# A change to a kernel

A Trainium2 kernel in Tile for eight cores. Each change is traced through the code before it is run; then its result is given, and at the end why.

## The inputs

From the reference program:

~~~python
kernel_name = 'mk_sandwich_d1_jaxref_r8_2bfc5d'
~~~

The reference program's inputs, by name, type and shape, before any split over the cores:

~~~text
L0_attn_x: bfloat16 [8, 512, 128]
L0_attn_wq: bfloat16 [1, 128, 128]
L0_attn_wk: bfloat16 [1, 128, 128]
L0_attn_wv: bfloat16 [1, 128, 128]
L0_attn_wo: bfloat16 [1, 128, 128]
L0_ffn_g1: bfloat16 [128]
L0_ffn_g2: bfloat16 [128]
L0_ffn_w_down: bfloat16 [128, 64]
L0_ffn_wq: bfloat16 [64, 64]
L0_ffn_wk: bfloat16 [64, 64]
L0_ffn_wv: bfloat16 [64, 64]
L0_ffn_w_up: bfloat16 [64, 128]
L0_ffn_router_w: bfloat16 [128, 8]
L0_ffn_w1: bfloat16 [8, 128, 256]
L0_ffn_w2: bfloat16 [8, 256, 128]
L0_ffn_w3: bfloat16 [8, 128, 256]
~~~

## The kernel

This version passes the check below.

~~~python
import numpy as np
import ml_dtypes
from concourse import mybir
F32 = mybir.dt.float32
F16 = mybir.dt.float16
BF = mybir.dt.bfloat16
AF = mybir.ActivationFunctionType
ALU = mybir.AluOpType
AX = mybir.AxisListType
EPS = 1e-5
def input_shard_spec():
    return {"L0_attn_x": (("core_a", "core_b", "hbm"), None, None)}
def _tables():
    f32 = np.float32
    pos = np.arange(512, dtype=f32)
    fr = np.power(f32(10000.0), -np.arange(64, dtype=f32) / f32(64)).astype(f32)
    ang = (pos[None, :] * fr[:, None]).astype(f32)
    c, s = np.cos(ang), np.sin(ang)
    m = f32(128.0 ** -0.5)
    ropeA = np.stack([np.concatenate([c, c], 0) * m, np.concatenate([-s, s], 0) * m], 1)
    inv = (f32(1.0) / np.power(f32(10000.0), np.arange(0, 4, 2, dtype=f32) / f32(4))).astype(f32)
    a2 = (pos[None, :] * inv[:, None]).astype(f32)
    ropeB = np.zeros((128, 2, 512), f32)
    for f in range(2):
        ropeB[:64, f] = np.cos(a2[f])[None]
        ropeB[64:, f] = np.sin(a2[f])[None]
    ropeB *= f32(0.5 ** 0.5)
    ident = np.eye(128, dtype=f32)
    i = np.arange(128)
    h = i % 64
    j64 = np.arange(64)
    r = i % 32
    I2 = (h[:, None] == j64[None, :]).astype(f32)
    maskA = np.where(i[None, :] <= i[:, None], 0.0, -1e30)
    maskR = np.where(j64[None, :] <= h[:, None], 0.0, -1e30)
    maskE = np.where(j64[None, :] >= h[:, None], 0.0, -1e30)
    cols = np.zeros((128, 10), f32)
    for s in range(2):
        cols[:, s] = ((r < 24) & ((r % 8) // 4 == s)) | (r == 24 + s)
        cols[:, 2 + s] = i // 64 == s
    cols[:, 4] = -1.0 * ((r >= 8) & (r < 16))
    cols[:, 5] = -1.0 * ((r >= 16) & (r < 24)) + ((r == 24) | (r == 25))
    cols[:, 6] = (r == 24) | (r == 25)
    cols[:, 7] = EPS
    cols[:, 8] = EPS * EPS
    cols[:, 9] = np.e
    sel8 = np.zeros((128, 8, 128), f32)
    for e in range(8):
        sel8[e, e, :] = 1.0
    c16 = np.concatenate([ident, I2, ropeA.reshape(128, -1)], 1).astype(np.float16)
    cb = np.concatenate([maskA, maskR, maskE], 1).astype(ml_dtypes.bfloat16)
    c32 = np.concatenate([cols, ident, ropeB.reshape(128, -1)], 1).astype(f32)
    return c16, cb, c32, sel8[:8].reshape(8, -1).astype(np.float16)
def kernel(tc, ins, outs):
    nc = tc.nc
    out = outs[0]
    c16n, cbn, c32n, sel8n = [np.ascontiguousarray(a) for a in _tables()]
    c16d = nc.inline_tensor(c16n, name="c16tab")
    cbd = nc.inline_tensor(cbn, name="cbtab")
    c32d = nc.inline_tensor(c32n, name="c32tab")
    sel8d = nc.inline_tensor(sel8n, name="sel8tab")
    x = ins["L0_attn_x"]
    with (
        tc.sbuf_pool(name="sb", bufs=1) as sb,
        tc.sbuf_pool(name="wk", bufs=3) as wk,
        tc.psum_pool(name="ps", bufs=1) as ps,
    ):
        def S(shape, dt, name):
            return sb.tile(shape, dt, name=name)
        def W(shape, dt, name):
            return wk.tile(shape, dt, name=name)
        def rs():
            return ps.tile([128, 512], F32, name="rs", tag="rs", bufs=3)
        def es():
            return ps.tile([128, 512], F32, name="es", tag="es", bufs=3)
        def mm(shape, dt=F32):
            return ps.tile(shape, dt, name="mt", tag="mt", bufs=2)
        nc.scalar.preload_act_table_set("natural_log_exp_and_others")
        x_sb = S([128, 4, 128], BF, "x_sb")
        c16 = S([128, c16n.shape[1]], F16, "c16")
        c32 = S([128, c32n.shape[1]], F32, "c32")
        cb = S([128, 256], BF, "cb")
        sel8 = S([8, 8, 128], F16, "sel8")
        wA = S([128, 4, 128], BF, "wA")
        wAs = S([128, 2, 128], BF, "wAs")
        wB = S([128, 2, 64], BF, "wB")
        wv = S([64, 64], BF, "wv")
        wd = S([128, 2, 64], BF, "wd")
        gb = S([128, 2], BF, "gb")
        wup = S([64, 128], BF, "wup")
        rw = S([128, 8], BF, "rw")
        w1 = S([128, 8, 256], BF, "w1")
        w3 = S([128, 8, 256], BF, "w3")
        w2 = S([128, 8, 2, 128], BF, "w2")
        nc.sync.dma_start(out=x_sb[:], in_=x[0].rearrange("(t p) d -> p t d", p=128))
        nc.scalar.dma_start(out=c32[:, 0:138], in_=c32d[:, 0:138])
        nc.sync.dma_start(out=c16[:], in_=c16d[:, :])
        nc.scalar.dma_start(out=wA[:, 0, :], in_=ins["L0_attn_wq"][0])
        nc.sync.dma_start(out=wA[:, 1, :], in_=ins["L0_attn_wk"][0])
        nc.scalar.dma_start(out=wA[:, 2, :], in_=ins["L0_attn_wv"][0])
        nc.sync.dma_start(out=wA[:, 3, :], in_=ins["L0_attn_wo"][0])
        nc.sync.dma_start(out=cb[:], in_=cbd[:, :])
        nc.sync.dma_start(out=gb[:, 0:1], in_=ins["L0_ffn_g1"].rearrange("(p o) -> p o", o=1))
        nc.sync.dma_start(out=wd[:, 0, :], in_=ins["L0_ffn_w_down"][:, :])
        nc.gpsimd.dma_start(out=c32[:, 138:], in_=c32d[:, 138:])
        for n, nm in enumerate(("L0_ffn_wq", "L0_ffn_wk")):
            nc.gpsimd.dma_start(out=wB[0:64, n, :], in_=ins[nm][:, :])
            nc.gpsimd.dma_start(out=wB[64:128, n, :], in_=ins[nm][:, :])
        nc.sync.dma_start(out=wv[:], in_=ins["L0_ffn_wv"][:, :])
        nc.sync.dma_start(out=wup[:], in_=ins["L0_ffn_w_up"][:, :])
        nc.sync.dma_start(out=gb[:, 1:2], in_=ins["L0_ffn_g2"].rearrange("(p o) -> p o", o=1))
        nc.sync.dma_start(out=rw[:], in_=ins["L0_ffn_router_w"][:, :])
        nc.sync.dma_start(out=sel8[:], in_=sel8d[:, :].rearrange("p (e j) -> p e j", e=8))
        nc.sync.dma_start(out=w1[:], in_=ins["L0_ffn_w1"].rearrange("e d f -> d e f"))
        nc.sync.dma_start(out=w3[:], in_=ins["L0_ffn_w3"].rearrange("e d f -> d e f"))
        nc.sync.dma_start(out=w2[:], in_=ins["L0_ffn_w2"].rearrange("e (c f) d -> f e c d", f=128))
        id16 = c16[:, 0:128]
        I2 = c16[:, 128:192]
        ropeA = c16[:, 192:1216].rearrange("p (k t) -> p k t", k=2)
        slotm = c32[:, 0:2]
        halfm = c32[:, 2:4]
        lomq, lomk, onesk = c32[:, 4:5], c32[:, 5:6], c32[:, 6:7]
        epsb, eps2b = c32[:, 7:8], c32[:, 8:9]
        id32 = c32[:, 10:138]
        ropeB = c32[:, 138:1162].rearrange("p (f t) -> p f t", f=2)
        maskA, maskR, maskE = cb[:, 0:128], cb[:, 128:192], cb[:, 192:256]
        WB = S([128, 2, 16, 4, 8], F16, "WB")
        tw = S([128, 2, 32, 4], F16, "tw")
        NM = S([128, 4, 2, 2, 128], F16, "NM")
        vp = S([128, 8, 8, 10], F16, "vp")
        zero = S([128, 256], BF, "zero")
        nc.gpsimd.memset(WB[:], 0.0)
        nc.gpsimd.memset(tw[:], 0.0)
        nc.gpsimd.memset(NM[:], 0.0)
        nc.gpsimd.memset(vp[:], 0.0)
        nc.gpsimd.memset(vp[0:64, :, :, 4:5], 1.0)
        nc.gpsimd.memset(vp[64:128, :, :, 9:10], 1.0)
        nc.gpsimd.memset(zero[:], 0.0)
        g32 = S([128, 2], F32, "g32")
        def rsqrt(dst, src, n, scale=1.0, bias=None):
            l = W([128, n], F32, "lnv")
            nc.scalar.activation(l[:], src, AF.Ln, bias=bias if bias is not None else epsb, scale=scale)
            nc.scalar.activation(dst, l[:], AF.Exp, scale=-0.5)
        stA = S([128, 4, 6], F32, "stA")
        mvA = S([128, 4, 2], F32, "mvA")
        rA = S([128, 4], F32, "rA")
        hA = S([128, 4, 128], F16, "hA")
        hAT = S([128, 512], F16, "hAT")
        for t in range(4):
            nc.vector.bn_stats(stA[:, t, :], x_sb[:, t, :])
            nc.vector.bn_aggr(mvA[:, t, :], stA[:, t, :])
        rsqrt(rA[:], mvA[:, :, 1], 4)
        pt = mm([128, 4, 128], F16)
        for t in range(4):
            nc.vector.tensor_scalar(hA[:, t, :], x_sb[:, t, :], mvA[:, t, 0:1], rA[:, t:t + 1], op0=ALU.subtract, op1=ALU.mult)
            nc.tensor.transpose(pt[:, t, :], hA[:, t, :], id16)
        nc.vector.tensor_copy(wAs[:, :, 0:64], wA[:, 0:2, 64:128])
        nc.vector.tensor_copy(wAs[:, :, 64:128], wA[:, 0:2, 0:64])
        nc.scalar.copy(hAT[:, 0:256], pt[:, 0:2, :].rearrange("p a b -> p (a b)"))
        nc.scalar.copy(hAT[:, 256:512], pt[:, 2:4, :].rearrange("p a b -> p (a b)"))
        pw = mm([128, 128])
        wvT = S([128, 128], BF, "wvT")
        nc.tensor.matmul(pw[:], lhsT=wA[:, 2, :], rhs=id16, start=True, stop=True)
        nc.scalar.copy(wvT[:], pw[:])
        pw2 = mm([128, 128])
        wvo = S([128, 128], F16, "wvo")
        wst = S([128, 6], F32, "wst")
        wmv = S([128, 2], F32, "wmv")
        nc.tensor.matmul(pw2[:], lhsT=wvT[:], rhs=wA[:, 3, :], start=True, stop=True)
        nc.vector.bn_stats(wst[:], pw2[:])
        nc.vector.bn_aggr(wmv[:], wst[:])
        nc.vector.tensor_scalar(wvo[:], pw2[:], wmv[:, 0:1], None, op0=ALU.subtract)
        qkr = S([128, 2, 512], F16, "qkr")
        vA = S([128, 4, 128], F16, "vA")
        for hf in range(2):
            cols = slice(256 * hf, 256 * hf + 256)
            for n in (1, 0):
                p = es()
                for k, w in enumerate((wA, wAs)):
                    nc.tensor.matmul(p[:, 256 * k:256 * k + 256], lhsT=w[:, n, :], rhs=hAT[:, cols], start=True, stop=True)
                tt = W([128, 2, 256], F16, "ropet")
                nc.vector.tensor_tensor(tt[:], p[:].rearrange("p (k t) -> p k t", k=2), ropeA[:, :, cols], ALU.mult)
                nc.vector.tensor_tensor(qkr[:, n, cols], tt[:, 0, :], tt[:, 1, :], ALU.add)
        pv = mm([128, 4, 128])
        for t in range(4):
            nc.tensor.matmul(pv[:, t, :], lhsT=hAT[:, 128 * t:128 * t + 128], rhs=wvo[:], start=True, stop=True)
        nc.scalar.copy(vA[:], pv[:])
        nc.gpsimd.tensor_copy(wd[:, 1, :], wd[:, 0, :])
        nc.gpsimd.tensor_copy(g32[:], gb[:])
        for f in range(2):
            src = wB[:].rearrange("p n (h d) -> p (n h) d", d=4)
            nc.gpsimd.tensor_copy(tw[0:64, f, :, 2 * f:2 * f + 2], src[0:64, :, 2 * f:2 * f + 2])
            nc.gpsimd.tensor_scalar_mul(tw[64:128, f, :, 2 * f:2 * f + 1], src[64:128, :, 2 * f + 1:2 * f + 2], -1.0)
            nc.gpsimd.tensor_copy(tw[64:128, f, :, 2 * f + 1:2 * f + 2], src[64:128, :, 2 * f:2 * f + 1])
            nc.gpsimd.tensor_copy(WB[:, f, :, 0:3, :], tw[:, f].rearrange("p (a s) d -> p a (s d)", s=2).unsqueeze(2).to_broadcast([128, 16, 3, 8]))
        x1 = S([128, 4, 128], F32, "x1")
        z = S([128, 4, 128], F32, "z")
        smA = S([128, 4], F32, "smA")
        es2 = S([128, 4], F32, "es2")
        rr = S([128, 4], F32, "rr")
        PA = [None] * 4
        TA = (3, 2, 1, 0)
        for t in TA:
            N = 128 * (t + 1)
            s = rs()
            nc.tensor.matmul(s[:, :N], lhsT=qkr[:, 0, 128 * t:128 * t + 128], rhs=qkr[:, 1, 0:N], start=True, stop=False)
            nc.tensor.matmul(s[:, N - 128:N], lhsT=id16, rhs=maskA, start=False, stop=True)
            nm = W([128, 1], F32, "nmA")
            nc.vector.tensor_reduce(nm[:], s[:, :N], axis=AX.X, op=ALU.max, negate=True)
            PA[t] = S([128, N], F16, f"PA{t}")
            nc.scalar.activation(PA[t][:], s[:, :N], AF.Exp, bias=nm[:], accum_out=smA[:, t:t + 1])
        rps = {}
        for t in TA:
            N = 128 * (t + 1)
            pT = mm([128, 512], F16)
            for j in range(t + 1):
                nc.tensor.transpose(pT[:, 128 * j:128 * j + 128], PA[t][:, 128 * j:128 * j + 128], id16)
            PTa = W([128, 512], F16, "PTa")
            nc.vector.tensor_copy(PTa[:, :N], pT[:, :N])
            r = es() if t else rs()
            rps[t] = r
            for j in range(t + 1):
                nc.tensor.matmul(r[:, 0:128], lhsT=PTa[:, 128 * j:128 * j + 128], rhs=vA[:, j, :], start=(j == 0), stop=(j == t))
            st = W([128, 6], F32, "st")
            mv = W([128, 2], F32, "mv")
            nc.vector.bn_stats(st[:], r[:, 0:128])
            nc.vector.bn_aggr(mv[:], st[:])
            nc.vector.tensor_scalar(es2[:, t:t + 1], smA[:, t:t + 1], EPS, smA[:, t:t + 1], op0=ALU.mult, op1=ALU.mult)
            rsqrt(rr[:, t:t + 1], mv[:, 1:2], 1, bias=es2[:, t:t + 1])
            nc.vector.scalar_tensor_tensor(x1[:, t, :], r[:, 0:128], rr[:, t:t + 1], x_sb[:, t, :], op0=ALU.mult, op1=ALU.add)
        stB = S([128, 4, 6], F32, "stB")
        mvB = S([128, 4, 2], F32, "mvB")
        rz = S([128, 4], F32, "rz")
        rh = S([128, 4], F32, "rh")
        hB = S([128, 4, 128], F16, "hB")
        hT = S([128, 512], F16, "hBT")
        for t in TA:
            nc.vector.bn_stats(stB[:, t, :], x1[:, t, :])
            nc.vector.bn_aggr(mvB[:, t, :], stB[:, t, :])
        rsqrt(rh[:], mvB[:, :, 1], 4, scale=1.0 + EPS, bias=eps2b)
        rsqrt(rz[:], mvB[:, :, 1], 4)
        pt = mm([128, 4, 128], F16)
        for t in range(4):
            nc.vector.tensor_scalar(hB[:, t, :], x1[:, t, :], mvB[:, t, 0:1], rh[:, t:t + 1], op0=ALU.subtract, op1=ALU.mult)
            nc.tensor.transpose(pt[:, t, :], hB[:, t, :], id16)
        nc.scalar.activation(hT[:], pt[:].rearrange("p a b -> p (a b)"), AF.Copy, scale=g32[:, 0:1])
        for t in range(4):
            nc.gpsimd.tensor_scalar(z[:, t, :], x1[:, t, :], mvB[:, t, 0:1], rz[:, t:t + 1], op0=ALU.subtract, op1=ALU.mult)
        pc = mm([128, 512])
        nc.tensor.matmul(pc[:], lhsT=wd[:].rearrange("p a b -> p (a b)"), rhs=hT[:], start=True, stop=True)
        cs = S([128, 2, 512], F16, "cs")
        for f in range(2):
            nc.vector.tensor_tensor(cs[:, f, :], pc[:], ropeB[:, f, :], ALU.mult)
        cv = S([64, 512], F16, "cv")
        nc.scalar.copy(cv[:], pc[0:64, :])
        qf = S([128, 2, 512], F16, "qf")
        kf = S([128, 2, 512], F16, "kf")
        qm = S([128, 2, 8, 2, 64], F16, "qm")
        km = S([128, 2, 8, 2, 64], F16, "km")
        for T in range(2):
            for n in (1, 0):
                p = es() if n else rs()
                for f in range(2):
                    nc.tensor.matmul(p[:], lhsT=WB[:, f, 8 * n + 4 * T:8 * n + 4 * T + 4].rearrange("p g r c -> p (g r c)"), rhs=cs[:, f, :], start=(f == 0), stop=(f == 1))
                hi = W([128, 512], F16, "hi")
                if n:
                    nc.scalar.activation(hi[:], p[:], AF.Identity, bias=onesk)
                    nc.vector.scalar_tensor_tensor(kf[:, T, :], hi[:], lomk, p[:], op0=ALU.mult, op1=ALU.add)
                else:
                    nc.scalar.copy(hi[:], p[:])
                    nc.vector.scalar_tensor_tensor(qf[:, T, :], hi[:], lomq, p[:], op0=ALU.mult, op1=ALU.add)
            for s in range(2):
                nc.vector.tensor_scalar(qm[:, T, :, s, :], qf[:, T, :].rearrange("p (u i) -> p u i", u=8), slotm[:, s:s + 1], None, op0=ALU.mult)
            for s in range(2):
                nc.gpsimd.tensor_scalar(km[:, T, :, s, :], kf[:, T, :].rearrange("p (u i) -> p u i", u=8), slotm[:, s:s + 1], None, op0=ALU.mult)
        pvb = mm([128, 8, 8, 4])
        wvs = wv[:].rearrange("p (a s d) -> p a s d", s=2, d=4)
        for u in range(8):
            for s in range(2):
                nc.tensor.matmul(pvb[64 * s:64 * s + 64, u].rearrange("p a d -> p (a d)"), lhsT=cv[:, 64 * u:64 * u + 64], rhs=wvs[:, :, s, :], start=True, stop=True)
        for s in range(2):
            r0 = 64 * s
            nc.scalar.copy(vp[r0:r0 + 64, :, :, 5 * s:5 * s + 4], pvb[r0:r0 + 64])
        nmr = S([128, 4, 2, 2, 4], F32, "nmr")
        PW = [128 * (2 * t + 1) + 64 for t in range(4)]
        PT = [S([128, 4, 2, PW[t]], F16, f"PT{t}") for t in range(4)]
        res = S([128, 4, 128], F32, "res")
        tT = S([128, 512], F16, "tT")
        gT = S([8, 512], F16, "gT")
        def row_jobs(t, Ts):
            jobs = []
            per = []
            for ub in range(2):
                per.append([(T, ub) for T in Ts])
            if t == 0:
                per = [per[0] + per[1]]
            for segs in per:
                for g in range(4):
                    jobs.append(("row", t, g, segs))
            return jobs
        def exp_jobs(t, Ts):
            jobs = []
            order = (2, 3, 0, 1)
            if t == 0:
                return [("exp", t, g, [(T, u) for T in Ts for u in range(2)]) for g in order]
            cut = {1: [(0, 4)], 2: [(0, 3), (3, 6)], 3: [(0, 4), (4, 8)]}[t]
            for T in Ts:
                for a, b in cut:
                    for g in order:
                        jobs.append(("exp", t, g, [(T, u) for u in range(a, b)]))
            return jobs
        def emit(jobs):
            st = []
            for kind, t, g, segs in jobs:
                pl, c = [], 0
                for T, u in segs:
                    n = 64 * (2 * t + u + 1) if kind == "row" else (64 if u == 2 * t + 1 else 128)
                    pl.append((T, u, c, n))
                    c += n
                st.append((kind, t, g, pl, c, rs() if kind == "row" else es()))
            for i in range(max(len(s[3]) for s in st)):
                for kind, t, g, pl, c, bank in st:
                    if i >= len(pl):
                        continue
                    T, u, c0, n = pl[i]
                    R = slice(32 * g, 32 * g + 32)
                    if kind == "row":
                        nc.tensor.matmul(bank[:, c0:c0 + n], lhsT=qm[R, T, 2 * t + u].rearrange("p s i -> p (s i)"), rhs=kf[R, T, 0:n], start=(i == 0), stop=False, skip_group_check=True)
                    else:
                        nc.tensor.matmul(bank[:, c0:c0 + n], lhsT=km[R, T, u].rearrange("p s i -> p (s i)"), rhs=qf[R, T, 128 * t + 128 - n:128 * t + 128], start=(i == 0), stop=(i == len(pl) - 1 and u < 2 * t), skip_group_check=True)
            for kind, t, g, pl, c, bank in st:
                for T, u, c0, n in pl:
                    if kind == "row":
                        nc.tensor.matmul(bank[:, c0 + n - 64:c0 + n], lhsT=id16, rhs=maskR, start=False, stop=((T, u, c0, n) == pl[-1]), skip_group_check=True)
                    elif u >= 2 * t:
                        nc.tensor.matmul(bank[:, c0:c0 + 64], lhsT=id16, rhs=maskE, start=False, stop=((T, u, c0, n) == pl[-1]), skip_group_check=True)
            for kind, t, g, pl, c, bank in st:
                if kind == "row":
                    for ub in range(2):
                        ss = [s for s in pl if s[1] == ub]
                        if not ss:
                            continue
                        c0, n, k = ss[0][2], ss[0][3], len(ss)
                        T0 = ss[0][0]
                        nc.vector.tensor_reduce(nmr[:, t, T0:T0 + k, ub, g], bank[:, c0:c0 + k * n].rearrange("p (k n) -> p k n", k=k), axis=AX.X, op=ALU.max, negate=True)
                else:
                    T, u = pl[0][0], pl[0][1]
                    if t == 0:
                        o = PT[t][:, g].rearrange("p a b -> p (a b)")
                    else:
                        o = PT[t][:, g, T, 128 * u:128 * u + c]
                    nc.scalar.activation(o, bank[:, 0:c], AF.Exp)
        def run(rows, exps):
            rows, exps = list(rows), list(exps)
            nb = max((len(rows) + 1) // 2, (len(exps) + 1) // 2)
            ir = ie = 0
            for b in range(nb):
                jr = -(-len(rows) * (b + 1) // nb)
                je = -(-len(exps) * (b + 1) // nb)
                emit(rows[ir:jr] + exps[ie:je])
                ir, ie = jr, je
        def nm_phase(t, Ts):
            T0, k = Ts[0], len(Ts)
            o = NM[:, t, T0:T0 + k].rearrange("p a u (g r) -> p (a u) g r", g=4)[:, :, :, 24:26]
            nc.vector.tensor_tensor(o, nmr[:, t, T0:T0 + k].rearrange("p a u g -> p (a u) g").unsqueeze(3).to_broadcast([128, 2 * k, 4, 2]),
                                    halfm.unsqueeze(1).unsqueeze(1).to_broadcast([128, 2 * k, 4, 2]), ALU.mult)
            p = mm([128, 2, 2, 64])
            for T in Ts:
                for u in range(2):
                    nc.tensor.matmul(p[:, T, u, :], lhsT=NM[:, t, T, u, :], rhs=I2, start=True, stop=True)
            q = qf[:, T0:T0 + k, 128 * t:128 * t + 128]
            nc.vector.tensor_tensor(q, p[:, T0:T0 + k].rearrange("p a u i -> p a (u i)"), q, ALU.add)
        def pv_phase(t, o, Ts):
            for T in Ts:
                for g in range(4):
                    a = 4 * T + g
                    for u in range(2 * t + 1):
                        nc.tensor.matmul(o[:, a, :], lhsT=PT[t][:, g, T, 128 * u:128 * u + 128], rhs=vp[:, u, a, :], start=(a == 0 and u == 0), stop=False, skip_group_check=True)
                    nc.tensor.matmul(o[64:128, a, :], lhsT=PT[t][:, g, T, PW[t] - 64:], rhs=vp[:, 2 * t + 1, a, :], start=False, stop=(a == 7), skip_group_check=True)
        def post(t):
            tk = slice(128 * t, 128 * t + 128)
            o = mm([128, 8, 10])
            pv_phase(t, o, (0, 1))
            oh = o[:].rearrange("p a (s d) -> p (a s) d", s=2)
            ri = W([128, 16], F32, "ri")
            nc.vector.reciprocal(ri[:], oh[:, :, 4])
            on = W([128, 64], F16, "on")
            nc.vector.tensor_tensor(on[:].rearrange("p (h d) -> p h d", d=4), oh[:, :, 0:4], ri[:].unsqueeze(2).to_broadcast([128, 16, 4]), ALU.mult)
            pT = mm([64, 128], F16)
            nc.tensor.transpose(pT[:], on[:], id16)
            oT = W([64, 128], F16, "oTb")
            nc.scalar.copy(oT[:], pT[:])
            pu = mm([128, 128])
            nc.tensor.matmul(pu[:], lhsT=oT[:], rhs=wup[:], start=True, stop=True)
            nc.vector.tensor_tensor(res[:, t, :], pu[:], z[:, t, :], ALU.add)
            sq = W([128, 128], F16, "sq")
            ss = W([128, 1], F32, "ss")
            nc.scalar.activation(sq[:], res[:, t, :], AF.Square, accum_out=ss[:])
            rt = W([128, 1], F32, "rt")
            rsqrt(rt[:], ss[:], 1, scale=1.0 / 128.0)
            t16 = W([128, 128], F16, "t16")
            nc.vector.tensor_scalar(t16[:], res[:, t, :], rt[:], None, op0=ALU.mult)
            p = mm([128, 128], F16)
            nc.tensor.transpose(p[:], t16[:], id16)
            nc.scalar.activation(tT[:, tk], p[:], AF.Copy, scale=g32[:, 1:2])
            pl = mm([128, 8])
            nc.tensor.matmul(pl[:], lhsT=tT[:, tk], rhs=rw[:], start=True, stop=True)
            lg = W([128, 8], F32, "lg")
            nc.vector.tensor_copy(lg[:], pl[:])
            m8 = W([128, 8], F32, "m8")
            nc.vector.max(m8[:], lg[:])
            ng = W([128, 1], F32, "ng")
            nc.vector.tensor_scalar(ng[:], m8[:, 0:1], -1.0, None, op0=ALU.mult)
            ex = W([128, 8], F32, "ex")
            nc.scalar.activation(ex[:], lg[:], AF.Exp, bias=ng[:])
            ge = W([128, 8], F32, "ge")
            gs = W([128, 1], F32, "gs")
            nc.vector.scalar_tensor_tensor(ge[:], lg[:], m8[:, 1:2], ex[:], op0=ALU.is_ge, op1=ALU.mult, accum_out=gs[:])
            gr = W([128, 1], F32, "gr")
            nc.vector.reciprocal(gr[:], gs[:])
            ga = W([128, 8], F16, "ga")
            nc.vector.tensor_scalar(ga[:], ge[:], gr[:], None, op0=ALU.mult)
            pg = mm([8, 128], F16)
            nc.tensor.transpose(pg[:], ga[:], id16)
            nc.vector.tensor_copy(gT[:, tk], pg[:])
        phases = [(3, (0,)), (3, (1,)), (2, (0,)), (2, (1,)), (1, (0, 1)), (0, (0, 1))]
        prev = []
        for n, (t, Ts) in enumerate(phases):
            run(row_jobs(t, Ts), prev)
            nm_phase(t, Ts)
            if n == 2:
                pass
            if n >= 1:
                pt_, pTs = phases[n - 1]
                if pTs[-1] == 1:
                    post(pt_)
            prev = exp_jobs(t, Ts)
        run([], prev)
        post(0)
        mine = S([128, 4, 128], BF, "mine")
        every = S([128, 8, 512], BF, "every")
        y = mm([128, 4, 128])
        for hf in (1, 0):
            hc = slice(256 * hf, 256 * hf + 256)
            yh = y[:, 2 * hf:2 * hf + 2, :]
            nc.tensor.matmul(yh.rearrange("p a b -> p (a b)"), lhsT=zero[:, 0:128], rhs=zero[:], start=True, stop=False, skip_group_check=True)
            for e in range(8):
                pg = mm([128, 256])
                nc.tensor.matmul(pg[:], lhsT=sel8[:, e, :], rhs=gT[:, hc], start=True, stop=True)
                tg = W([128, 256], F16, "tg")
                nc.vector.tensor_tensor(tg[:], pg[:], tT[:, hc], ALU.mult)
                a = es()
                b = rs()
                for c in range(2):
                    nc.tensor.matmul(a[:, 256 * c:256 * c + 256], lhsT=w1[:, e, 128 * c:128 * c + 128], rhs=tT[:, hc], start=True, stop=True)
                for c in range(2):
                    nc.tensor.matmul(b[:, 256 * c:256 * c + 256], lhsT=w3[:, e, 128 * c:128 * c + 128], rhs=tg[:], start=True, stop=True)
                sa = W([128, 512], F16, "sa")
                nc.scalar.activation(sa[:], a[:], AF.Silu)
                hd = W([128, 512], F16, "hd")
                nc.vector.tensor_tensor(hd[:], b[:], sa[:], ALU.mult)
                for c in range(2):
                    for t in range(2):
                        nc.tensor.matmul(yh[:, t, :], lhsT=hd[:, 256 * c + 128 * t:256 * c + 128 * t + 128], rhs=w2[:, e, c, :], start=False, stop=(e == 7 and c == 1), skip_group_check=True)
        nc.scalar.preload_act_table_set("natural_log_exp_and_others")
        stF = S([128, 4, 6], F32, "stF")
        mvF = S([128, 4, 2], F32, "mvF")
        rf = S([128, 4], F32, "rf")
        fin = S([128, 4, 128], F32, "fin")
        nc.vector.tensor_tensor(fin[:], y[:], res[:], ALU.add)
        for t in range(4):
            nc.vector.bn_stats(stF[:, t, :], fin[:, t, :])
            nc.vector.bn_aggr(mvF[:, t, :], stF[:, t, :])
        rsqrt(rf[:], mvF[:, :, 1], 4)
        for t in range(4):
            fn = W([128, 128], F32, "fn")
            nc.vector.tensor_scalar(fn[:], fin[:, t, :], mvF[:, t, 0:1], rf[:, t:t + 1], op0=ALU.subtract, op1=ALU.mult)
            nc.vector.tensor_tensor(mine[:, t, :], fn[:], x1[:, t, :], ALU.add)
        with tc.collective(replica_groups=[list(range(8))], shared_outs=[every[:]], sems=1) as cc:
            (recv,) = cc.sems
            cc.remote_dma_broadcast_einops(every[:], mine[:].rearrange("p a b -> p (a b)"), remote_sem=recv, repeat="R p f -> S p R f")
            cc.wait_inc(recv, 16, acquire=[every[:]])
        nc.sync.dma_start(out=out[:, :, :].rearrange("b (t p) d -> p (b t) d", p=128), in_=every[:].rearrange("p r (t d) -> p (r t) d", t=4))
~~~

## The check

Each version is built for the chip and then run in the instruction-level simulator with its race detector on. The run must end, and the outputs must be finite and agree with the reference within bounds. A version can fail by a data race, a semaphore race, a deadlock, NaN or inf, wrong values, a read of memory that it has not written, or a refusal by the build. The simulator fills memory that was never written with NaN and refuses most reads of bytes that still belong to an earlier tile. Tile gives a tile its slot at its first write; tiles of one tag take their slots in the order in which the code first writes them, while other ready work may be reordered; a deadlock over slots is found when the kernel is built. The race detector takes semaphore waits and drains, with what follows from them, as order. Queue order serves between TensorE's matmuls and transposes, except in the row-tile case below; on another engine it does not order a compute instruction's write after an earlier compute instruction's read, whatever the distance. It also counts as data races, when nothing orders them, two engines on one PSUM bank and 32-partition quadrant, reads included; two matmuls from different row tiles of one tiling mode into one bank and quadrant; and two Pool instructions in which different Q7 cores both read or both write the same 16 partitions, the cores being counted from each operand's start partition. A wait on an engine's compute instruction covers its earlier compute instructions. Most reads of SBUF or PSUM bytes last written under another tensor's name are refused, padding included.

## Change 1, to the kernel above

~~~diff
--- before.py
+++ after.py
@@ -1,3 +1,4 @@
+import itertools
 import numpy as np
 import ml_dtypes
 from concourse import mybir
@@ -128,7 +129,7 @@
         tw = S([128, 2, 32, 4], F16, "tw")
         NM = S([128, 4, 2, 2, 128], F16, "NM")
         vp = S([128, 8, 8, 10], F16, "vp")
-        zero = S([128, 256], BF, "zero")
+        zero = S([128, 512], BF, "zero")
         nc.gpsimd.memset(WB[:], 0.0)
         nc.gpsimd.memset(tw[:], 0.0)
         nc.gpsimd.memset(NM[:], 0.0)
@@ -350,20 +351,13 @@
                     else:
                         o = PT[t][:, g, T, 128 * u:128 * u + c]
                     nc.scalar.activation(o, bank[:, 0:c], AF.Exp)
-        def run(rows, exps):
-            rows, exps = list(rows), list(exps)
-            nb = max((len(rows) + 1) // 2, (len(exps) + 1) // 2)
-            ir = ie = 0
-            for b in range(nb):
-                jr = -(-len(rows) * (b + 1) // nb)
-                je = -(-len(exps) * (b + 1) // nb)
-                emit(rows[ir:jr] + exps[ie:je])
-                ir, ie = jr, je
-        def nm_phase(t, Ts):
+        def nm_expand(t, Ts):
             T0, k = Ts[0], len(Ts)
             o = NM[:, t, T0:T0 + k].rearrange("p a u (g r) -> p (a u) g r", g=4)[:, :, :, 24:26]
             nc.vector.tensor_tensor(o, nmr[:, t, T0:T0 + k].rearrange("p a u g -> p (a u) g").unsqueeze(3).to_broadcast([128, 2 * k, 4, 2]),
                                     halfm.unsqueeze(1).unsqueeze(1).to_broadcast([128, 2 * k, 4, 2]), ALU.mult)
+        def nm_apply(t, Ts):
+            T0, k = Ts[0], len(Ts)
             p = mm([128, 2, 2, 64])
             for T in Ts:
                 for u in range(2):
@@ -377,7 +371,11 @@
                     for u in range(2 * t + 1):
                         nc.tensor.matmul(o[:, a, :], lhsT=PT[t][:, g, T, 128 * u:128 * u + 128], rhs=vp[:, u, a, :], start=(a == 0 and u == 0), stop=False, skip_group_check=True)
                     nc.tensor.matmul(o[64:128, a, :], lhsT=PT[t][:, g, T, PW[t] - 64:], rhs=vp[:, 2 * t + 1, a, :], start=False, stop=(a == 7), skip_group_check=True)
-        def post(t):
+        tg = S([128, 8, 512], F16, "tg")
+        magic = S([128, 9], F32, "magic")
+        nc.gpsimd.memset(magic[:, 0:8], float(np.e))
+        nc.gpsimd.memset(magic[:, 8:9], -0.5)
+        def post(t, pool_math):
             tk = slice(128 * t, 128 * t + 128)
             o = mm([128, 8, 10])
             pv_phase(t, o, (0, 1))
@@ -386,10 +384,12 @@
             nc.vector.reciprocal(ri[:], oh[:, :, 4])
             on = W([128, 64], F16, "on")
             nc.vector.tensor_tensor(on[:].rearrange("p (h d) -> p h d", d=4), oh[:, :, 0:4], ri[:].unsqueeze(2).to_broadcast([128, 16, 4]), ALU.mult)
+            yield
             pT = mm([64, 128], F16)
             nc.tensor.transpose(pT[:], on[:], id16)
             oT = W([64, 128], F16, "oTb")
             nc.scalar.copy(oT[:], pT[:])
+            yield
             pu = mm([128, 128])
             nc.tensor.matmul(pu[:], lhsT=oT[:], rhs=wup[:], start=True, stop=True)
             nc.vector.tensor_tensor(res[:, t, :], pu[:], z[:, t, :], ALU.add)
@@ -397,22 +397,35 @@
             ss = W([128, 1], F32, "ss")
             nc.scalar.activation(sq[:], res[:, t, :], AF.Square, accum_out=ss[:])
             rt = W([128, 1], F32, "rt")
-            rsqrt(rt[:], ss[:], 1, scale=1.0 / 128.0)
+            if pool_math:
+                v = W([128, 1], F32, "vv")
+                nc.vector.tensor_scalar(v[:], ss[:], 1.0 / 128.0, EPS, op0=ALU.mult, op1=ALU.add)
+                nc.gpsimd.tensor_tensor(rt[:], v[:], magic[:, 8:9], ALU.pow)
+            else:
+                rsqrt(rt[:], ss[:], 1, scale=1.0 / 128.0)
             t16 = W([128, 128], F16, "t16")
             nc.vector.tensor_scalar(t16[:], res[:, t, :], rt[:], None, op0=ALU.mult)
+            yield
+            yield
             p = mm([128, 128], F16)
             nc.tensor.transpose(p[:], t16[:], id16)
             nc.scalar.activation(tT[:, tk], p[:], AF.Copy, scale=g32[:, 1:2])
+            yield
             pl = mm([128, 8])
             nc.tensor.matmul(pl[:], lhsT=tT[:, tk], rhs=rw[:], start=True, stop=True)
             lg = W([128, 8], F32, "lg")
             nc.vector.tensor_copy(lg[:], pl[:])
             m8 = W([128, 8], F32, "m8")
             nc.vector.max(m8[:], lg[:])
-            ng = W([128, 1], F32, "ng")
-            nc.vector.tensor_scalar(ng[:], m8[:, 0:1], -1.0, None, op0=ALU.mult)
             ex = W([128, 8], F32, "ex")
-            nc.scalar.activation(ex[:], lg[:], AF.Exp, bias=ng[:])
+            if pool_math:
+                d = W([128, 8], F32, "dd")
+                nc.vector.tensor_scalar(d[:], lg[:], m8[:, 0:1], None, op0=ALU.subtract)
+                nc.gpsimd.tensor_tensor(ex[:], magic[:, 0:8], d[:], ALU.pow)
+            else:
+                ng = W([128, 1], F32, "ng")
+                nc.vector.tensor_scalar(ng[:], m8[:, 0:1], -1.0, None, op0=ALU.mult)
+                nc.scalar.activation(ex[:], lg[:], AF.Exp, bias=ng[:])
             ge = W([128, 8], F32, "ge")
             gs = W([128, 1], F32, "gs")
             nc.vector.scalar_tensor_tensor(ge[:], lg[:], m8[:, 1:2], ex[:], op0=ALU.is_ge, op1=ALU.mult, accum_out=gs[:])
@@ -420,48 +433,94 @@
             nc.vector.reciprocal(gr[:], gs[:])
             ga = W([128, 8], F16, "ga")
             nc.vector.tensor_scalar(ga[:], ge[:], gr[:], None, op0=ALU.mult)
+            yield
+            yield
             pg = mm([8, 128], F16)
             nc.tensor.transpose(pg[:], ga[:], id16)
             nc.vector.tensor_copy(gT[:, tk], pg[:])
+            yield
+        def gating(hf):
+            hc = slice(256 * hf, 256 * hf + 256)
+            for e in range(0, 8, 2):
+                pg = mm([128, 2, 256])
+                for i in range(2):
+                    nc.tensor.matmul(pg[:, i, :], lhsT=sel8[:, e + i, :], rhs=gT[:, hc], start=True, stop=True)
+                gb16 = W([128, 2, 256], F16, "gb16")
+                nc.scalar.copy(gb16[:], pg[:])
+                for i in range(2):
+                    nc.gpsimd.tensor_tensor(tg[:, e + i, hc], gb16[:, i, :], tT[:, hc], ALU.mult)
+                yield
+        bg = []
+        def advance():
+            for g in list(bg):
+                if next(g, "end") == "end":
+                    bg.remove(g)
         phases = [(3, (0,)), (3, (1,)), (2, (0,)), (2, (1,)), (1, (0, 1)), (0, (0, 1))]
-        prev = []
-        for n, (t, Ts) in enumerate(phases):
-            run(row_jobs(t, Ts), prev)
-            nm_phase(t, Ts)
-            if n == 2:
-                pass
-            if n >= 1:
-                pt_, pTs = phases[n - 1]
-                if pTs[-1] == 1:
-                    post(pt_)
-            prev = exp_jobs(t, Ts)
-        run([], prev)
-        post(0)
+        LAG = 1
+        msched = tc.manual_schedule(engines={mybir.EngineType.PE})
+        msched.__enter__()
+        rq = []
+        for p, (t, Ts) in enumerate(phases):
+            js = row_jobs(t, Ts)
+            for i in range(0, len(js), 2):
+                rq.append((js[i:i + 2], p if i + 2 >= len(js) else None))
+        eq = []
+        pend = None
+        while rq or eq or pend is not None:
+            jr, closes = rq.pop(0) if rq else ([], None)
+            je = []
+            opens = None
+            if eq:
+                je, opens = eq.pop(0)
+            emit(jr + je)
+            if pend is not None:
+                nm_apply(*phases[pend])
+                js = exp_jobs(*phases[pend])
+                for i in range(0, len(js), 2):
+                    eq.append((js[i:i + 2], phases[pend] if i + 2 >= len(js) else None))
+                pend = None
+            if closes is not None:
+                nm_expand(*phases[closes])
+                pend = closes
+            advance()
+            if opens is not None and opens[1][-1] == 1:
+                t = opens[0]
+                bg.append(itertools.chain(post(t, t <= 1), gating(t // 2)) if t % 2 == 0 else post(t, t <= 1))
+                if t == 2:
+                    first = bg[-1]
         mine = S([128, 4, 128], BF, "mine")
         every = S([128, 8, 512], BF, "every")
         y = mm([128, 4, 128])
+        while first in bg:
+            advance()
+        prev = None
+        def finish_y(hf, e, hd):
+            for c in range(2):
+                for t in range(2):
+                    nc.tensor.matmul(y[:, 2 * hf + t, :], lhsT=hd[:, 256 * c + 128 * t:256 * c + 128 * t + 128], rhs=w2[:, e, c, :], start=False, stop=(e == 7 and c == 1), skip_group_check=True)
+        nc.tensor.matmul(y[:].rearrange("p a b -> p (a b)"), lhsT=zero[:, 0:128], rhs=zero[:], start=True, stop=False, skip_group_check=True)
         for hf in (1, 0):
+            if hf == 0:
+                while bg:
+                    advance()
             hc = slice(256 * hf, 256 * hf + 256)
-            yh = y[:, 2 * hf:2 * hf + 2, :]
-            nc.tensor.matmul(yh.rearrange("p a b -> p (a b)"), lhsT=zero[:, 0:128], rhs=zero[:], start=True, stop=False, skip_group_check=True)
             for e in range(8):
-                pg = mm([128, 256])
-                nc.tensor.matmul(pg[:], lhsT=sel8[:, e, :], rhs=gT[:, hc], start=True, stop=True)
-                tg = W([128, 256], F16, "tg")
-                nc.vector.tensor_tensor(tg[:], pg[:], tT[:, hc], ALU.mult)
                 a = es()
                 b = rs()
                 for c in range(2):
                     nc.tensor.matmul(a[:, 256 * c:256 * c + 256], lhsT=w1[:, e, 128 * c:128 * c + 128], rhs=tT[:, hc], start=True, stop=True)
                 for c in range(2):
-                    nc.tensor.matmul(b[:, 256 * c:256 * c + 256], lhsT=w3[:, e, 128 * c:128 * c + 128], rhs=tg[:], start=True, stop=True)
+                    nc.tensor.matmul(b[:, 256 * c:256 * c + 256], lhsT=w3[:, e, 128 * c:128 * c + 128], rhs=tg[:, e, hc], start=True, stop=True)
                 sa = W([128, 512], F16, "sa")
                 nc.scalar.activation(sa[:], a[:], AF.Silu)
                 hd = W([128, 512], F16, "hd")
                 nc.vector.tensor_tensor(hd[:], b[:], sa[:], ALU.mult)
-                for c in range(2):
-                    for t in range(2):
-                        nc.tensor.matmul(yh[:, t, :], lhsT=hd[:, 256 * c + 128 * t:256 * c + 128 * t + 128], rhs=w2[:, e, c, :], start=False, stop=(e == 7 and c == 1), skip_group_check=True)
+                if prev:
+                    finish_y(*prev)
+                prev = (hf, e, hd)
+                advance()
+        finish_y(*prev)
+        msched.__exit__(None, None, None)
         nc.scalar.preload_act_table_set("natural_log_exp_and_others")
         stF = S([128, 4, 6], F32, "stF")
         mvF = S([128, 4, 2], F32, "mvF")
~~~

### Trace

1. The diff, in order.
- `itertools` is imported.
- `zero` grows from [128,256] to [128,512] BF.
- `run` goes, and `nm_phase` splits into `nm_expand` (DVE write of `NM`) and `nm_apply` (PE into an "mt" bank, DVE add into `qf`).
- `tg` becomes one [128,8,512] F16 tile in `sb`; `magic` [128,9] F32 is new.
- `post` becomes a generator with a `pool_math` branch using `ALU.pow` on Pool.
- `gating(hf)` is new: "mt" banks, `gb16` with tag bufs 3, and Pool writes of `tg`.
- `bg`/`advance` and the `rq`/`eq`/`pend` loop replace the phase loop, under `tc.manual_schedule` for PE.
- The expert loop starts `y` with one 512-column zero matmul and defers `w2` matmuls by one expert.

2. The queue loop, by count. Row jobs number 8 for each of the first five phases and 4 for t=0, so pairs are 4,4,4,4,4,2, which is 22 iterations (0 to 21). Phases close at iterations 3, 7, 11, 15, 19, 21 and are applied at 4, 8, 12, 16, 20, 22. Can `pend` be overwritten before it is applied? At each iteration the `if pend is not None` block resets it before `pend = closes`, so no phase is lost. Exp pairs are popped at 5–8, 9–12, 13–16, 17–20, 21–24 and 25–26. The condition `rq or eq or pend is not None` holds at 22, when only `pend` and the t=1 exps remain, so t=0 is not dropped.

3. Does any exp read `qf` before its maximum is added? `nm_apply(*phases[pend])` is emitted before `exp_jobs` enters `eq`, and exps pop in the next iteration or later. The exp rhs is `qf[R, T, 128 * t + 128 - n:128 * t + 128]`, only tile t's columns. Row jobs read `qm` and `kf`, not `qf`. The added value is therefore in place, and earlier phases touch other columns or another T.

4. Does `post(t)` start before all of `PT[t]` exists? `opens` is set only on a phase's last exp pair, and the test `opens[1][-1] == 1` takes the phase with T=1. For t=3 that is iteration 12, t=2 at 20, t=1 at 24, t=0 at 26. The append follows `advance()`, so each first runs an iteration later. The T=0 phases of t=3 and t=2 were emitted before.

5. `post` has 8 yields, `gating` 4. `post(3)` runs at 13–21. `post(2)` plus `gating(1)` takes 13 calls from 21 to 33. Its gating begins at call 9, iteration 29, when `gT[:, 256:512]` and `tT` of tiles 2 and 3 have both been written. `while first in bg` supplies 27–33; `post(1)` takes nine calls, 25–33, and is finished; `post(0)` has done seven. In the hf=1 experts `advance()` gives `post(0)` and `gating(0)` their last six calls, done by e=5; the `while bg` loop before hf=0 finishes anything left. `gating(0)` reads `gT[:, 0:256]`, tiles 0 and 1, both complete.

6. The "mt" slots: two banks, and `y` holds one from its zero matmul to the final add. Can PE, in fixed code order, wait for a slot freed only by a later PE instruction? In each generator step the tile is written and then read before the `yield`: `o` by the two DVE operations, `pT` by `nc.scalar.copy`, `pu` by the DVE add into `res`, `p` by the ACT copy, `pl` by `tensor_copy`, `pg` by ACT or DVE. `nm_apply`'s `p` is consumed at once. So none straddles a step, and the one remaining bank turns over. `y = mm(...)` is written only after the `while first in bg` loop, so it does not occupy a slot earlier. Banks total 3+3+2 = 8, as before.

7. The "rs"/"es" tags: `emit(jr + je)` takes at most two rows and two exps, against three slots each, and their readers follow in the same `emit`. In the expert loop `a` and `b` are read in the same trip. `hd` of e-1 lives while `hd` of e is written: two of three slots; `finish_y` of e-1 frees one before e+1. Tags shared by interleaved posts (`t16`, `ga`, `oTb`) have at most two or three generators live, each tile read within two of its own steps, so no cycle forms.

8. Row tiles: each job's bank takes one g only, then a 128-row mask matmul. When a later job with another g takes the bank, the slot's release has waited for the DVE or ACT reader, which waited for the matmuls. That gives the order which PE queue order would not give across row tiles.

9. `y` accumulation: the zero matmul with `start=True` covers `y[:]`, 512 fp32 columns, one bank. The Trainium skill's PSUM page says `first_mm` clears the bank's bits and sets those of the written columns; later `start=False` matmuls then add. Both halves share one start, so hf=0 cannot clear hf=1's sum. `zero[:]` is memset over all 512 columns. In `gating`, two `start=True` matmuls share a bank on disjoint columns; the second clears bits, not data, and nothing accumulates.

10. New operands. Pool's `tensor_tensor` takes `v`, `magic`, `d`, `gb16`, `tT`, all SBUF; `pg` reaches it through the ACT copy. All start at partition 0 and cover 128 partitions, so a partition stays with one Q7 core. `magic` columns 0–7 and 8 are memset before any read. `v` is mean square plus EPS, positive; `pow(e, d)` with d ≤ 0 stays finite. Is `ALU.pow` accepted on Pool? The Trainium skill does not say; the constant column `np.e` only hints at such use, and this stays an uncertainty.

11. Values: the gate is fp16 in `gT`, selected by 1.0, so `gb16` is exact and the product is what DVE made. `prev` carries hf, so `finish_y` writes `y[:, 2 * hf + t, :]` correctly across the switch; the last call closes e=7 of hf=0. Space grows by roughly 10 KiB per partition, small beside the tile sums.

12. Weighing: no order, slot or value fault was found. The riskiest new access is `y` holding one of two "mt" banks while generators run; the in-step read before every `yield` closes it. What remains open is builder acceptance of Pool `pow` and the fixed PE schedule. The forecast is that it passes.

Verdict before the run: it passes the check (chance of passing: 77 in 100).

### Result

The version passed the check.

## Why change 1 passed

A near version read memory that it had not written, or went out of bounds:

~~~text
concourse.bass_interp.WorkerFailure: Worker process crashed during simulation: 1 (exit code 1), 2 (exit code 1), 3 (exit code 1), 4 (exit code 1), 5 (exit code 1), 6 (exit code 1), 7 (exit code 1), 8 (exit code 1)
Worker 1 raised RuntimeError: Attempt to read data for sbuf tensor tg_448 (id: 99) accessed memory that's uninitialized
(The other workers' errors are in this exception's `raised`, and on stderr.)
~~~

From that version to this one:

~~~diff
--- before.py
+++ after.py
@@ -1,2 +1,3 @@
+import itertools
 import numpy as np
 import ml_dtypes
@@ -455,6 +456,4 @@
                 if next(g, "end") == "end":
                     bg.remove(g)
-                else:
-                    break
         phases = [(3, (0,)), (3, (1,)), (2, (0,)), (2, (1,)), (1, (0, 1)), (0, (0, 1))]
         LAG = 1
@@ -486,11 +485,13 @@
             advance()
             if opens is not None and opens[1][-1] == 1:
-                bg.append(post(opens[0], opens[0] == 0))
-                if opens[0] == 2:
-                    bg.append(gating(1))
+                t = opens[0]
+                bg.append(itertools.chain(post(t, t <= 1), gating(t // 2)) if t % 2 == 0 else post(t, t <= 1))
+                if t == 2:
+                    first = bg[-1]
         mine = S([128, 4, 128], BF, "mine")
         every = S([128, 8, 512], BF, "every")
         y = mm([128, 4, 128])
-        bg.append(gating(0))
+        while first in bg:
+            advance()
         prev = None
         def finish_y(hf, e, hd):
~~~

The easiest place to break is the first expert trip, hf=1, where `rhs=tg[:, e, hc]` reads columns 256 to 511 of `tg`. Only `gating(1)` writes them, and it now runs in generator steps. `while first in bg:` with `advance()` drains the chain `post(2)` plus `gating(1)` before that loop. Its 13 calls run at iterations 21 to 26, six of them, and then seven in the drain.

The near version had no drain before the hf=1 trips. Its `advance()` carried `else:` / `break`, so each call stopped at the first unfinished generator. `post(3)` took the calls at 13 to 21; `post(2)` could take only 21 to 26, six of its nine. `gating(1)`, behind it in `bg`, had not started when the expert loop read `tg`. That fits the message: `tg_448` "accessed memory that's uninitialized". The message names the tensor, not the instruction; the hf=1, e=0 read is likely.

For hf=0, `gating(0)` has already finished by e=5 of hf=1; the `while bg:` loop before its first read is a guard that finds nothing left.

The deciding rule is the check's, shown in the message: bytes must be written before a read. Tile orders a read after writes already traced; a write emitted later in the Python cannot feed it.

The trace in hindsight. The forecast was right. One detail is false: step 8 gives every job a 128-row mask matmul, but an exp job whose u are all below `2 * t` (the cut (0, 4) at t=3 and (0, 3) at t=2) gets none. The order that step 8 claims comes from the slot's release and does not rest on the mask. Step 5 decided it: 8 yields in `post` and 4 in `gating` give 13 calls for the chain, iterations 21 to 33, with `gating(1)` starting at 29; `post(1)` ends at 33, and `post(0)` with `gating(0)` needs six more calls, e=0 to e=5. These recount correctly. Step 12 ranked the `y` bank above the `tg` order, though step 5 had already closed the latter. Step 10 left Pool `ALU.pow` open as a builder question, and step 12 added the fixed PE schedule; the pass settles both for the builder and simulator. A chip run is not shown.

To carry over. When a producer is turned into generator steps advanced alongside other work, count the calls each generator gets before the first read of its output, and find the loop that drains the rest ahead of that read.
